# A change to a kernel

A Trainium2 kernel in Tile for eight cores. Each change is traced through the code before it is run; then its result is given, and at the end why.

## The inputs

From the reference program:

~~~python
kernel_name = 'mk_adaln_d1_jaxref_r8_78a280'
~~~

The reference program's inputs, by name, type and shape, before any split over the cores:

~~~text
L0_attn_x: bfloat16 [16, 256, 128]
L0_attn_time_decay: bfloat16 [1, 1, 128]
L0_attn_time_first: bfloat16 [1, 1, 128]
L0_attn_time_mix_k: bfloat16 [1, 1, 128]
L0_attn_time_mix_v: bfloat16 [1, 1, 128]
L0_attn_time_mix_r: bfloat16 [1, 1, 128]
L0_attn_Wk: bfloat16 [128, 128]
L0_attn_Wv: bfloat16 [128, 128]
L0_attn_Wr: bfloat16 [128, 128]
L0_attn_Wo: bfloat16 [128, 128]
L0_ffn_gate_w: bfloat16 [8, 128]
L0_ffn_w1: bfloat16 [8, 512, 128]
L0_ffn_w2: bfloat16 [8, 128, 512]
L0_ffn_w3: bfloat16 [8, 512, 128]
L0_c: bfloat16 [16, 128]
L0_wmod: bfloat16 [128, 768]
~~~

## The kernel

This version passes the check below.

~~~python
from contextlib import ExitStack
import concourse.bass as bass
from concourse.masks import make_identity
from concourse import mybir
F32 = mybir.dt.float32
BF16 = mybir.dt.bfloat16
F16 = mybir.dt.float16
U32 = mybir.dt.uint32
I32 = mybir.dt.int32
ALU = mybir.AluOpType
ACTF = mybir.ActivationFunctionType
AX = mybir.AxisListType
ET = mybir.EngineType
R8 = [list(range(8))]
EIGHT = ("core_a", "core_b", "hbm")
ORDER = """
csx vf1 vf2 st0 rsa0 dum csa csr rsb0 c2h csm c2l modm1 W128 wt0 xh0 moda vf0 W128 xt0 wa0 gt0 mc0 modm2 h0
om1 vf3 st1 wb0 rsa1 wt1 wdx wdm om2 wt2 modc rsb1 wb1 wa1 k0 g2 v0 xh1 g1 mc4 g3 wb2 wa2 gc0 xt1 sp0 dd0 fa10
vf4 h1 fe10 fa20 num fe20 r0 ea20 ea10 g4 k1 sb0 vcp0 ee20 nv0 sp1 dd1 erA0 ee10 f2v0 sa0 gs0 d1a0 d1b0 wos
erB0 fa21 ea11 d20 fa11 fe21 W1280 wot ea21 fe11 v1 f2v1 nu0 rcA0 rcB0 woc ee11 na0 sb1 gbt gt2 yT0 r1 d1a1
sa1 ee21 wo0 erA1 d1b1 gt1 erB1 gbc x20 s20 nu1 W1408 gwt r2a0 nv1 r2b0 d21 na1 rcA1 gwc xh20 rcB1 W1536 xt20
gc1 gc2 yT1 W1024 wo1 h20 A0 tab h2f0 S0 x21 gs1 gate0 A1 s21 R0L R0ma R0mb R0Ln W640 A2 S1 R0D R0Z1 S2 gs2
r2a1 R0ib R0ia R0Z2 R0E R0OH A3 R0X r2b1 W384 A4 R0K1 S3 xh21 xt21 B0 R0T1 S4 h2f1 R0K2 R0T2 h21 R0E1 R0sm
R0rs A5 B1 A6 R0OS S5 R0wt gate1 M0 S6 R1L wb_mm0 A7 wb_c0 wtp0 M1 S7 A8 wb_mm1 R1ma wr0 X01 S8 B2 wb_c1 wtd0
R1Ln P0 A9 R1mb P1 R1ib D0 R1D R1Z1 R1ia R1E A10 B3 S9 D1 R1Z2 A11 R1X X02 S10 M2 B4 D2 R1K1 R1OH A12 R1T1 M3
R1K2 R1T2 S11 C4 R1E1 S12 M4 B5 R1sm R1rs R1OS A13 X03 B6 D3 A14 D4 X05 S13 S14 A15 B7 R1wt M5 C6 wtp1 A16 D5
X04 S15 wr1 wtd1 B8 S16 B9 A17 M7 M8 M6 B10 C9 C10 A18 B11 X06 B12 D6 C11 X07 M12 S17 M10 M11 X100 D7 M9 B13
B14 S18 C13 B15 A19 X105 X111 D8 A20 X103 X115 X117 X114 D9 M15 D10 D11 M13 D12 M14 S20 S19 D13 D14 D15 A21
X101 X104 X102 B16 M16 X107 X110 yb0 A22 S21 S22 B17 B18 A23 M18 X106 C17 D16 B19 ft0 A24 B20 M17 S23 C19 M19
S24 B21 D17 A25 fo0 B22 C20 C22 X112 M21 M20 A26 D18 bc0 B23 S25 B24 B25 D19 A27 D20 M22 M23 D21 X113 D22 C25
S26 S27 D23 A28 B26 M24 yb10 S28 B27 C27 B28 ft10 M26 M25 fo10 M27 C28 A29 S29 A30 B29 X116 B30 S30 bc10 B31
A31 D24 M29 D25 D26 M28 S31 M30 M31 D27 D28 out0 D29 D30 D31 yg11 fo11 bc11 out11 out10
"""
def input_shard_spec():
    return {
        "L0_attn_x": (EIGHT, None, None),
        "L0_c": (EIGHT, None),
        "L0_ffn_w1": (EIGHT, None, None),
        "L0_ffn_w2": (EIGHT, None, None),
        "L0_ffn_w3": (EIGHT, None, None),
    }
def kernel(tc, ins, outs):
    nc = tc.nc
    V, S, G, T, SP = nc.vector, nc.scalar, nc.gpsimd, nc.tensor, nc.sync
    x_in = ins["L0_attn_x"]
    out = outs[0]
    with (
        ExitStack() as wctx,
        tc.sbuf_pool(name="const", bufs=1) as cp,
        tc.sbuf_pool(name="wts", bufs=1) as wp,
        tc.sbuf_pool(name="att", bufs=2) as ap,
        tc.sbuf_pool(name="moe", bufs=14) as mp,
        tc.psum_pool(name="ps", bufs=2) as pp,
        tc.tile_pool(name="dram", bufs=1, space=bass.MemoryType.DRAM) as dp,
        tc.manual_schedule(engines={ET.PE, ET.Activation, ET.DVE, ET.Pool, ET.SP}),
    ):
        NB = {"A": 2, "K": 2, "R": 3, "Y": 1}
        def bank(tag, dt=F32, n=512):
            return pp.tile([128, n], dt, name="ps" + tag, tag=tag, bufs=NB[tag])
        S.preload_act_table_set("natural_log_exp_and_others")
        x = cp.tile([128, 2, 2, 128], BF16, name="x")
        wl = [wp.tile([128, 512], BF16, name=f"wl{m}") for m in range(3)]
        wq = [wp.tile([128, 128], BF16, name=f"wq{m}") for m in range(4)]
        wmod = wp.tile([128, 768], BF16, name="wmod")
        cT = cp.tile([128, 2], BF16, name="cT")
        vec = [cp.tile([128, 1], BF16, name=f"vec{i}") for i in range(5)]
        gw = wp.tile([8, 128], BF16, name="gw")
        VN = ("time_mix_k", "time_mix_v", "time_mix_r", "time_decay", "time_first")
        def ld_x(q, b):
            q.dma_start(out=x[:, b], in_=x_in[b].rearrange("(p j) c -> p j c", j=2))
        def ld_vec(q, i):
            q.dma_start(out=vec[i][:], in_=ins["L0_attn_" + VN[i]].rearrange("a b c -> c (a b)"))
        def ld_up(q, m, n):
            q.dma_start(out=wl[m][:].rearrange("p (j h) -> p j h", j=4), in_=ins[n][0].rearrange("(p j) h -> p j h", j=4))
        def ld_w(q, i):
            q.dma_start(out=wq[i][:], in_=ins["L0_attn_" + ("Wk", "Wv", "Wr", "Wo")[i]][:, :])
        warm = cp.tile([128, 512], BF16, name="warm")
        V.memset(warm[:], 0.0)
        identf = cp.tile([128, 128], F32, name="identf")
        make_identity(nc, identf[:])
        ident = cp.tile([128, 128], BF16, name="ident")
        V.tensor_copy(ident[:], identf[:])
        epst = cp.tile([128, 1], F32, name="epst")
        V.memset(epst[:], 1e-5)
        wall = [wp.tile([128, 8, 512], BF16, name=f"wall{m}") for m in range(3)]
        cw = wctx.enter_context(tc.collective(replica_groups=R8, shared_outs=[wa[:] for wa in wall], sems=3, stream="w"))
        ld_x(SP, 0)
        S.dma_start(out=cT[:], in_=ins["L0_c"].rearrange("b c -> c b"))
        ld_x(SP, 1)
        ld_vec(G, 0)
        ld_w(G, 1)
        ld_w(SP, 0)
        S.dma_start(out=wmod[:], in_=ins["L0_wmod"][:, :])
        ld_w(G, 2)
        ld_up(S, 0, "L0_ffn_w1")
        ld_up(G, 1, "L0_ffn_w3")
        G.dma_start(out=wl[2][:], in_=ins["L0_ffn_w2"][0])
        ld_vec(SP, 1)
        ld_vec(SP, 2)
        ld_vec(SP, 3)
        ld_vec(SP, 4)
        SP.dma_start(out=gw[:], in_=ins["L0_ffn_gate_w"][:, :])
        ld_w(SP, 3)
        nhalf = cp.tile([128, 1], F32, name="nhalf")
        V.memset(nhalf[:], -0.5)
        c38 = cp.tile([128, 1], F32, name="c38")
        V.memset(c38[:], 38.0)
        iotai = cp.tile([128, 8], U32, name="iotai")
        G.iota(iotai[:], pattern=[[1, 8]], base=0, channel_multiplier=0)
        st_ = [{n: ap.tile([128, 257], F32, name=n) for n in ("h", "pr", "sa", "sb")} for _ in range(2)]
        for s in st_:
            for n, v in (("h", 0.0), ("pr", -1e38), ("sa", 0.0), ("sb", 0.0)):
                V.memset(s[n][:, 0:1], v)
        wps = bank("Y")
        def dummy(n, cols=512):
            for _ in range(n):
                T.matmul(wps[:, 0:cols], lhsT=warm[:, 0:128], rhs=warm[:, 0:cols], start=True, stop=True)
        mod = cp.tile([128, 6, 2], F32, name="mod")
        vecf = cp.tile([128, 5], F32, name="vecf")
        wdec = cp.tile([128, 1], F32, name="wdec")
        nu = cp.tile([128, 1], F32, name="nu")
        wA = [wp.tile([128, 128], F32, name=f"wA{i}") for i in range(3)]
        wB = [wp.tile([128, 128], F32, name=f"wB{i}") for i in range(3)]
        def w_a(i):
            wqp = OPS["wqp"]
            S.activation(wA[i][:], wqp[:, i * 128 : (i + 1) * 128], ACTF.Copy, scale=vecf[:, i : i + 1])
        def w_b(i, act):
            wqp = OPS["wqp"]
            if act:
                S.activation(wB[i][:], wqp[:, i * 128 : (i + 1) * 128], ACTF.Copy, scale=om[:, i : i + 1])
                return
            V.tensor_sub(wB[i][:], wqp[:, i * 128 : (i + 1) * 128], wA[i][:])
        def to_f32(i, eng):
            eng.tensor_copy(vecf[:, i : i + 1], vec[i][:])
        def ln_stats(b, src):
            s = st_[b]
            st = ap.tile([128, 2, 6], F32, name="st")
            mv = ap.tile([128, 2, 2], F32, name="mv")
            for j in range(2):
                V.bn_stats(st[:, j], src[:, j])
            for j in range(2):
                V.bn_aggr(mv[:, j], st[:, j])
            s["mv"] = mv
        def ln_rs_a(b, pool_pow=False):
            s = st_[b]
            s["rs"] = rs = ap.tile([128, 2], F32, name="rs")
            if pool_pow:
                G.tensor_scalar_add(rs[:], s["mv"][:, :, 1], 1e-5)
            else:
                S.activation(rs[:], s["mv"][:, :, 1], ACTF.Ln, bias=epst[:])
        def ln_rs_b(b, pool_pow=False):
            rs = st_[b]["rs"]
            if pool_pow:
                G.tensor_tensor(rs[:], rs[:], nhalf[:].to_broadcast([128, 2]), ALU.pow)
            else:
                S.activation(rs[:], rs[:], ACTF.Exp, scale=-0.5)
        def ln_nm(b):
            s = st_[b]
            nm = ap.tile([128, 2], F32, name="nm")
            V.scalar_tensor_tensor(nm[:], s["mv"][:, :, 0], -1.0, s["rs"][:], ALU.mult, ALU.mult)
            s["nm"] = nm
        def ln_xh(b, src, act):
            s = st_[b]
            dst = ap.tile([128, 2, 128], F32, name="xh")
            for j in range(2):
                if act:
                    S.activation(dst[:, j], src[:, j], ACTF.Identity, bias=s["nm"][:, j : j + 1], scale=s["rs"][:, j : j + 1])
                else:
                    V.tensor_scalar(dst[:, j], src[:, j], s["mv"][:, j, 0:1], s["rs"][:, j : j + 1], ALU.subtract, ALU.mult)
            s["xh"] = dst
        H2F_OWN = ()
        def xh_t2(b):
            s = st_[b]
            s["tf"] = bank("A")
            for j in range(2):
                T.transpose(s["tf"][:, j * 128 : (j + 1) * 128], s["xh"][:, j], identf[:])
        def xh_t(b):
            s = st_[b]
            s["tp"] = bank("A")
            for j in range(2):
                T.transpose(s["tp"][:, j * 128 : (j + 1) * 128], s["xh"][:, j], identf[:])
        woT = wp.tile([128, 2, 128], F16, name="woT")
        gg = cp.tile([128, 2, 2], F32, name="gg")
        gwT = wp.tile([128, 8], F32, name="gwT")
        wog = cp.tile([128, 2, 128], F32, name="wog")
        def wo_scale():
            for b in range(2):
                S.activation(wog[:, b], wq[3][:], ACTF.Copy, scale=gg[:, 0, b : b + 1])
        wst, wpt = {}, {}
        def gather_t(m):
            pt = bank("R", BF16, 512)
            for j in range(4):
                src = wl[m][:, j * 128 : (j + 1) * 128] if m < 2 else wl[2][:].rearrange("p (q j) -> p j q", j=4)[:, j]
                T.transpose(pt[:, j * 128 : (j + 1) * 128], src, ident[:])
            wpt[m] = pt
        def gather_c(m, act):
            wst[m] = wp.tile([128, 512], BF16, name=f"wst{m}")
            if act:
                S.copy(wst[m][:], wpt[m][:])
            else:
                V.tensor_copy(wst[m][:], wpt[m][:])
        def gather_s(m):
            inc = cw.remote_dma_broadcast_einops(wall[m][:], wst[m][:], remote_sem=cw.sems[m], repeat="R p f -> S p R f")
            cw.wait_inc(cw.sems[m], inc, acquire=[wall[m][:]])
        x2 = cp.tile([128, 2, 2, 128], F32, name="x2")
        def h_(b):
            s = st_[b]
            S.activation(s["h"][:, 1:257].rearrange("c (p j) -> c j p", j=2), s["tp"][:, 0:256].rearrange("c (j p) -> c j p", j=2),
                         ACTF.Identity, bias=mod[:, 0, b : b + 1], scale=mod[:, 1, b : b + 1])
        def proj(b, i):
            s = st_[b]
            if i == 0:
                s["k"] = bank("K")[:, 0:256]
            elif i == 1:
                s["vr"] = bank("R")
            dst = s["k"] if i == 0 else s["vr"][:, (i - 1) * 256 : i * 256]
            T.matmul(dst, lhsT=wA[i][:], rhs=s["h"][:, 1:257], start=True, stop=False)
            T.matmul(dst, lhsT=wB[i][:], rhs=s["h"][:, 0:256], start=False, stop=True)
        def att(n, dt=F32):
            return ap.tile([128, 256], dt, name=n)
        def scan_p(b):
            s = st_[b]
            V.tensor_tensor_scan(s["pr"][:, 1:257], wdec[:].to_broadcast([128, 256]), s["k"], -1e38, ALU.add, ALU.max)
        def dd(b):
            s = st_[b]
            s["d"] = att("d")
            V.tensor_sub(s["d"][:], s["k"], s["pr"][:, 0:256])
        def v_copy(b):
            s = st_[b]
            s["v"] = att("v")
            S.copy(s["v"][:], s["vr"][:, 0:256])
        def scan_b(b):
            s = st_[b]
            V.tensor_tensor_scan(s["sb"][:, 1:257], s["f1"][:], s["f2"][:], 0.0, ALU.mult, ALU.add)
        def f2v_(b, eng):
            s = st_[b]
            s["f2v"] = att("f2v")
            eng.tensor_mul(s["f2v"][:], s["f2"][:], s["v"][:] if "v" in s else s["vr"][:, 0:256])
        def scan_a(b):
            s = st_[b]
            V.tensor_tensor_scan(s["sa"][:, 1:257], s["f1"][:], s["f2v"][:], 0.0, ALU.mult, ALU.add)
        def den2(b):
            s = st_[b]
            V.scalar_tensor_tensor(s["den"][:], s["er"][:], 1.0, s["den"][:], ALU.add, ALU.mult)
        def nv_(b, eng):
            s = st_[b]
            s["nv"] = att("nv")
            eng.tensor_mul(s["nv"][:], s["e2"][:], s["v"][:] if "v" in s else s["vr"][:, 0:256])
        def num_(b, eng):
            s = st_[b]
            s["num"] = att("num")
            eng.tensor_mul(s["num"][:], s["e1"][:], s["sa"][:, 0:256])
        def num_add(b, eng):
            s = st_[b]
            eng.tensor_add(s["num"][:], s["num"][:], s["nv"][:])
        def yT_(b, eng):
            s = st_[b]
            s["yT"] = att("yT", F16)
            eng.tensor_mul(s["yT"][:], s["num"][:], s["den"][:])
        def wo_mm(b):
            s = st_[b]
            s["po"] = bank("A")
            for j in range(2):
                T.matmul(s["po"][:, j * 128 : (j + 1) * 128], lhsT=s["yT"][:].rearrange("d (p j) -> d j p", j=2)[:, j], rhs=woT[:, b], start=True, stop=True)
        def x2_(b):
            V.tensor_add(x2[:, b], st_[b]["po"][:, 0:256].rearrange("p (j c) -> p j c", j=2), x[:, b])
        def gate(b):
            s = st_[b]
            lp = bank("A")
            for j in range(2):
                T.matmul(lp[:, j * 8 : (j + 1) * 8], lhsT=s["h2f"][:, j * 128 : (j + 1) * 128], rhs=gwT[:], start=True, stop=True)
            s["lp"] = lp
        def route_ops(b):
            s = st_[b]
            sh = [128, 2, 2, 8]
            L, Ln, m8 = (ap.tile([128, 2, 8], F32, name=n) for n in ("L", "Ln", "m8"))
            i8 = ap.tile([128, 2, 8], U32, name="i8")
            D, Z, OH, E, K = (ap.tile(sh, F32, name=n) for n in ("D", "Z", "OH", "E", "K"))
            sm = ap.tile([128, 2, 2], F32, name="sm")
            wt = ap.tile([128, 2, 8], BF16, name="wt")
            s["wt"] = wt
            Lb = L[:].unsqueeze(2).to_broadcast(sh)
            Mb = m8[:, :, 0:2].unsqueeze(3).to_broadcast(sh)
            return {
                "L": lambda: V.tensor_copy(L[:], s["lp"][:, 0:16].rearrange("p (j e) -> p j e", j=2)),
                "ma": lambda: V.max(m8[:, 0], L[:, 0]),
                "mb": lambda: V.max(m8[:, 1], L[:, 1]),
                "D": lambda: V.tensor_sub(D[:], Lb, Mb),
                "E": lambda: V.tensor_scalar(E[:], D[:], 0.0, 0.5, ALU.min, ALU.mult),
                "X": lambda: S.activation(E[:], E[:], ACTF.Tanh),
                "ia": lambda: V.max_index(i8[:, 0], m8[:, 0], L[:, 0]),
                "ib": lambda: V.max_index(i8[:, 1], m8[:, 1], L[:, 1]),
                "Ln": lambda: V.tensor_scalar_mul(Ln[:], L[:], -1.0),
                "Z1": lambda: V.tensor_tensor(Z[:], Ln[:].unsqueeze(2).to_broadcast(sh), Mb, ALU.max),
                "OH": lambda: V.tensor_tensor(OH[:], iotai[:].unsqueeze(1).unsqueeze(1).to_broadcast(sh),
                                              i8[:, :, 0:2].unsqueeze(3).to_broadcast(sh), ALU.is_equal),
                "Z2": lambda: V.scalar_tensor_tensor(Z[:], D[:], 50.0, Z[:], ALU.mult, ALU.add),
                "K1": lambda: V.tensor_scalar(K[:], Z[:], 0.0, None, ALU.is_ge),
                "K2": lambda: V.scalar_tensor_tensor(K[:, :, 1], OH[:, :, 0], 0.0, K[:, :, 1], ALU.is_equal, ALU.mult),
                "T1": lambda: V.tensor_scalar(D[:], E[:], -0.5, 0.5, ALU.mult, ALU.add),
                "T2": lambda: V.reciprocal(D[:], D[:]),
                "E1": lambda: V.scalar_tensor_tensor(E[:], D[:], -1.0, K[:], ALU.add, ALU.mult),
                "sm": lambda: V.reduce_sum(sm[:], E[:], axis=AX.X),
                "rs": lambda: V.reciprocal(sm[:], sm[:]),
                "OS": lambda: V.tensor_tensor(OH[:], OH[:], sm[:].unsqueeze(3).to_broadcast(sh), ALU.mult),
                "wt": lambda: V.tensor_add(wt[:], OH[:, :, 0], OH[:, :, 1]),
            }
        o = cp.tile([128, 2, 2, 128], BF16, name="o")
        og = [wp.tile([128, 8, 256], BF16, name="og0")]
        oh = [wp.tile([64, 8, 256], BF16, name=f"oh{h}") for h in range(2)]
        wtB = [cp.tile([128, 8, 256], BF16, name=f"wtB{b}") for b in range(2)]
        POOL_MULT = (6, 10, 11, 19, 28)
        DVE_XE = ('X00', 'X01', 'X04', 'X06', 'X101', 'X102', 'X104', 'X107', 'X110', 'X112', 'X113')
        NPE = 2
        ACT_WB, ACT_GC = (1, 2), (0,)
        NPOST = 1
        wbs = {}
        def route_mm(i):
            wbs[i] = wb = bank("A")
            for e in range(2):
                for j in range(2):
                    T.matmul(wb[:, e * 256 + j * 128 : e * 256 + (j + 1) * 128],
                             lhsT=st_[0]["wt"][:, j, 2 * i + e : 2 * i + e + 1].to_broadcast([128, 128]), rhs=ident[:], start=True, stop=True)
        def route_c(i):
            S.copy(wtB[0][:, 2 * i : 2 * i + 2], wbs[i][:].rearrange("p (e t) -> p e t", e=2))
        wrs = [ap.tile([8, 256], BF16, name="wr") for _ in range(2)]
        def dram_t(b):
            wbs["t", b] = bank("A", BF16, 512)
            for j in range(2):
                T.transpose(wbs["t", b][0:8, j * 128 : (j + 1) * 128], st_[b]["wt"][:, j], ident[:])
        def dram_c(b):
            V.tensor_copy(wrs[b][:], wbs["t", b][0:8, 0:256])
        def dram_d(b):
            e0 = 2 * NPE if b == 0 else 0
            wd = dp.tile([8, 256], BF16, name=f"wd{b}")
            SP.dma_start(out=wd[e0:8], in_=wrs[b][e0:8])
            SP.dma_start(out=wtB[b][:, e0:8], in_=wd[e0:8].unsqueeze(0).to_broadcast([128, 8 - e0, 256]))
        yacc = {}
        xes = {}
        hsq = {}
        pbs = {}
        sls = {}
        pas = {}
        def tok(t, h):
            return t[:].rearrange("c (j p) -> c j p", j=2)[:, :, h * 64 : (h + 1) * 64]
        def up(tag, w, rhs, e, q, half):
            ps = bank(tag)
            for k in range(4 if half else 2):
                fc = k if half else 2 * q + k
                n = 128 if half else 256
                dst = ps[:, k * n : (k + 1) * n]
                if half:
                    dst = dst.rearrange("f (j p) -> f j p", j=2)
                T.matmul(dst, lhsT=wall[w][:, e, fc * 128 : (fc + 1) * 128], rhs=rhs, start=True, stop=True)
            return ps
        def up_a1(b, e, q):
            h2 = st_[b]["h2"]
            pas[b, e, q] = up("K", 0, tok(h2, q) if b else h2[:], e, q, b)
        def up_a2(b, e, q):
            sl = mp.tile([128, 512], BF16, name="sl")
            S.activation(sl[:], pas[b, e, q][:], ACTF.Silu)
            sls[b, e, q] = sl
        def xe_(b, e, eng):
            xe = mp.tile([128, 256], BF16, name="xe")
            eng.tensor_mul(xe[:], wtB[b][:, e], st_[b]["h2"][:])
            xes[b, e] = xe
        def xe_half(e, h, eng):
            xe = mp.tile([128, 2, 64], BF16, name="xeh", bufs=16)
            eng.tensor_mul(xe[:], wtB[1][:, e].rearrange("c (j p) -> c j p", j=2)[:, :, h * 64 : (h + 1) * 64], tok(st_[1]["h2"], h))
            xes[1, e, h] = xe
        def up_b(b, e, q):
            if b:
                rhs = xes[1, e, q][:]
            else:
                rhs = (st_[0]["h2"] if e < NPOST else xes[0, e])[:]
            pbs[b, e, q] = up("R", 1, rhs, e, q, b)
        def mult(b, e, q, eng):
            pb, sl = pbs[b, e, q], sls[b, e, q]
            hh = mp.tile([128, 512], BF16, name="hh")
            eng.tensor_mul(hh[:], pb[:], sl[:])
            hsq[b, e, q] = hh
        def b_copy(b, e, q):
            bs = mp.tile([128, 512], BF16, name="bs")
            S.copy(bs[:], pbs[b, e, q][:])
            pbs[b, e, q] = bs
        def post_scale(b, e, q):
            hh = hsq[b, e, q]
            h3 = mp.tile([128, 512], BF16, name="h3")
            V.tensor_mul(h3[:].rearrange("p (k t) -> p k t", k=2), hh[:].rearrange("p (k t) -> p k t", k=2),
                         wtB[b][:, e].unsqueeze(1).to_broadcast([128, 2, 256]))
            hsq[b, e, q] = h3
        def down(b, e, q):
            if (e, q) == (0, 0):
                yacc[b] = bank("Y")[:, 0:256]
            for k in range(4 if b else 2):
                fc = k if b else 2 * q + k
                n = 128 if b else 256
                if b and q:
                    T.matmul(yacc[1][:, 128:256], lhsT=hsq[b, e, q][:, k * n : (k + 1) * n],
                             rhs=wall[2][:, e, fc * 128 : (fc + 1) * 128], start=e == 0 and fc == 0, stop=e == 7 and fc == 3)
                    continue
                T.matmul(yacc[b][:, q * 128 : (q + 1) * 128] if b else yacc[b], lhsT=wall[2][:, e, fc * 128 : (fc + 1) * 128],
                         rhs=hsq[b, e, q][:, k * n : (k + 1) * n], start=e == 0 and fc == 0, stop=e == 7 and fc == 3)
        def half_y(h):
            yb = mp.tile([128, 128], BF16, name="ybh")
            S.activation(yb[:], yacc[1][:, h * 128 : (h + 1) * 128], ACTF.Copy, scale=gg[:, 1, 1:2])
            OPS["ybh", h] = yb
        def half_t(h):
            OPS["fph", h] = fp = bank("A", BF16, 512)
            for j in range(2):
                T.transpose(fp[h * 64 : (h + 1) * 64, j * 128 : (j + 1) * 128], OPS["ybh", h][:, j * 64 : (j + 1) * 64], ident[:])
        def half_o(h):
            r = slice(h * 64, (h + 1) * 64)
            V.tensor_add(o[r, 1], OPS["fph", h][r, 0:256].rearrange("p (j c) -> p j c", j=2), x2[r, 1])
        gbB = cp.tile([128, 128], F32, name="gbB")
        def gb_t():
            OPS["gbp"] = gbp = bank("A")
            T.matmul(gbp[:, 0:128], lhsT=gg[:, 1, 1:2].to_broadcast([128, 128]), rhs=identf[:], start=True, stop=True)
        def last_g():
            V.tensor_mul(yacc[1][:, 128:256], yacc[1][:, 128:256], gbB[:])
        def last_o():
            for j in range(2):
                V.tensor_add(o[64:128, 1, j], yacc[1][j * 64 : (j + 1) * 64, 128:256], x2[64:128, 1, j])
        def half_s(h):
            co = OPS["co"]
            inc = co.remote_dma_broadcast_einops(oh[h][:], o[h * 64 : (h + 1) * 64, 1].rearrange("p j c -> p (j c)"), remote_sem=co.sems[h], repeat="R p f -> S p R f")
            co.wait_inc(co.sems[h], inc, acquire=[oh[h][:]])
        def half_out(h):
            SP.dma_start(out=out.rearrange("(r b) (p j) c -> b p r (j c)", b=2, j=2)[1][h * 64 : (h + 1) * 64], in_=oh[h][:])
        def finish1(b):
            yb = mp.tile([128, 256], BF16, name="yb")
            S.activation(yb[:], yacc[b], ACTF.Copy, scale=gg[:, 1, b : b + 1])
            st_[b]["yb"] = yb
        def finish_t(b):
            yb = st_[b]["yb"]
            st_[b]["fp"] = fp = bank("A", BF16, 512)
            for j in range(2):
                T.transpose(fp[:, j * 128 : (j + 1) * 128], yb[:, j * 128 : (j + 1) * 128], ident[:])
        def finish_o(b):
            V.tensor_add(o[:, b], st_[b]["fp"][:, 0:256].rearrange("p (j c) -> p j c", j=2), x2[:, b])
        def finish_s(b):
            with tc.collective(replica_groups=R8, shared_outs=[og[b][:]], sems=1, stream=f"o{b}") as cc:
                inc = cc.remote_dma_broadcast_einops(og[b][:], o[:, b].rearrange("p j c -> p (j c)"), remote_sem=cc.sems[0], repeat="R p f -> S p R f")
                cc.wait_inc(cc.sems[0], inc, acquire=[og[b][:]])
        def finish_out(b):
            SP.dma_start(out=out.rearrange("(r b) (p j) c -> b p r (j c)", b=2, j=2)[b], in_=og[b][:])
        nw = cp.tile([128, 1], F32, name="nw")
        om = cp.tile([128, 3], F32, name="om")
        cs = cp.tile([128, 2], F32, name="cs")
        rc = cp.tile([128, 2], F32, name="rc")
        cs2 = cp.tile([128, 2, 2], BF16, name="cs2")
        gsg = cp.tile([128, 2, 2], F32, name="gsg")
        graw = mod[:, 2:6:3]
        OPS = {}
        def mod_mm(r):
            if r[0] == 0:
                OPS["modp"] = bank("K")[:, 0:12].rearrange("p (i b) -> p i b", i=6)
            modp = OPS["modp"]
            for i in r:
                for hl in range(2):
                    T.matmul(modp[:, i], lhsT=wmod[:, i * 128 : (i + 1) * 128], rhs=cs2[:, hl], start=hl == 0, stop=hl == 1)
        def wd_neg():
            G.tensor_copy(nw[:], wdec[:])
            G.tensor_scalar_mul(wdec[:], wdec[:], -1.0)
        def act_exp(t, scale=1.0):
            S.activation(t[:], t[:], ACTF.Exp, scale=scale)
        def wo_t1():
            OPS["wop"] = wop = bank("A")
            for b in range(2):
                T.transpose(wop[:, b * 128 : (b + 1) * 128], wog[:, b], identf[:])
        def gw_t1():
            OPS["gwp"] = gwp = bank("A", BF16, 512)
            T.transpose(gwp[:, 0:8], gw[:], ident[0:8, 0:8])
        def wqp_t(i):
            if i == 0:
                OPS["wqp"] = bank("A", BF16, 512)
            T.transpose(OPS["wqp"][:, i * 128 : (i + 1) * 128], wq[i][:], ident[:])
        OPS.update({
            "dum": lambda: (dummy(7), dummy(1, 256)),
            "csx": lambda: S.activation(cs[:], cT[:], ACTF.Exp, scale=-1.0),
            "csa": lambda: V.tensor_scalar_add(cs[:], cs[:], 1.0),
            "csr": lambda: V.reciprocal(rc[:], cs[:]),
            "csm": lambda: V.tensor_mul(cs[:], rc[:], cT[:]),
            "c2h": lambda: V.tensor_mul(cs2[:, 0], rc[:], cT[:]),
            "c2l": lambda: V.tensor_sub(cs2[:, 1], cs[:], cs2[:, 0]),
            "modm1": lambda: mod_mm(range(2)),
            "modm2": lambda: mod_mm(range(2, 6)),
            "mc0": lambda: V.tensor_copy(mod[:, 0], OPS["modp"][:, 0]),
            "moda": lambda: V.tensor_scalar_add(mod[:, 1], OPS["modp"][:, 1], 1.0),
            "modc": lambda: V.tensor_copy(mod[:, 2:6], OPS["modp"][:, 2:6]),
            "mc4": lambda: V.tensor_scalar_add(mod[:, 4], mod[:, 4], 1.0),
            "wdx": lambda: S.activation(wdec[:], vecf[:, 3:4], ACTF.Exp),
            "wdm": wd_neg,
            "num": lambda: G.tensor_scalar_mul(nu[:], vecf[:, 4:5], -1.0),
            "g1": lambda: V.tensor_scalar(gsg[:], graw, 0.0, 2.0, ALU.is_ge, ALU.mult),
            "g2": lambda: V.tensor_scalar(gg[:], graw, 0.25, None, ALU.max),
            "g3": lambda: V.scalar_tensor_tensor(gg[:], graw, -1.0, gg[:], ALU.mult, ALU.max),
            "g4": lambda: V.scalar_tensor_tensor(gg[:], gsg[:], -1.0, gg[:], ALU.add, ALU.mult),
            "wos": wo_scale,
            "wot": wo_t1,
            "woc": lambda: S.copy(woT[:], OPS["wop"][:, 0:256].rearrange("p (b c) -> p b c", b=2)),
            "gbt": gb_t,
            "gbc": lambda: S.copy(gbB[:], OPS["gbp"][:, 0:128]),
            "gwt": gw_t1,
            "gwc": lambda: S.copy(gwT[:], OPS["gwp"][:, 0:8]),
            "tab": lambda: S.preload_act_table_set("silu_and_others"),
        })
        for i in range(5):
            OPS[f"vf{i}"] = lambda i=i: to_f32(i, V if i == 0 else G)
        for i in range(3):
            OPS[f"wt{i}"] = lambda i=i: wqp_t(i)
            OPS[f"wa{i}"] = lambda i=i: w_a(i)
            OPS[f"wb{i}"] = lambda i=i: w_b(i, i in ACT_WB)
            OPS[f"om{i}"] = lambda i=i: G.tensor_scalar(om[:, i : i + 1], vecf[:, i : i + 1], -1.0, 1.0, ALU.mult, ALU.add)
            OPS[f"gt{i}"] = lambda i=i: gather_t(i)
            OPS[f"gc{i}"] = lambda i=i: gather_c(i, i in ACT_GC)
            OPS[f"gs{i}"] = lambda i=i: gather_s(i)
        steps = [(0, e, q) for e in range(8) for q in range(2)] + [(1, e, h) for h in range(2) for e in range(8)]
        def batch_ops(b):
            s = st_[b]
            def new(k, dt=F32):
                s[k] = att(k, dt)
                return s[k]
            e_f2v, e_nv, e_nu, e_na, e_d1, e_yT = (
                (G, V, G, G, G, V) if b == 0 else (V, V, G, G, G, V)
            )
            act_xh1, act_ea, act_xh2, pool_r2, exp_rt, act_fa, dve_rc, act_h2f = ((False, False, False, False, False, False, False, False) if b == 0 else (False, False, False, True, False, True, False, True))
            r = {
                "st": lambda: ln_stats(b, x[:, b]),
                "rsa": lambda: ln_rs_a(b),
                "rsb": lambda: ln_rs_b(b),
                "nm": lambda: ln_nm(b),
                "xh": lambda: ln_xh(b, x[:, b], act_xh1),
                "xt": lambda: xh_t(b),
                "h": lambda: h_(b),
                "k": lambda: proj(b, 0),
                "v": lambda: proj(b, 1),
                "r": lambda: proj(b, 2),
                "sp": lambda: scan_p(b),
                "dd": lambda: dd(b),
                "fa1": (lambda: S.activation(new("f1")[:], s["d"][:], ACTF.Relu, bias=nw[:])) if act_fa else lambda: V.tensor_scalar(new("f1")[:], s["d"][:], wdec[:], 0.0, ALU.subtract, ALU.max),
                "fa2": (lambda: S.activation(new("f2")[:], s["d"][:], ACTF.Relu, bias=wdec[:], scale=-1.0)) if act_fa else lambda: V.tensor_scalar(new("f2")[:], s["d"][:], wdec[:], 0.0, ALU.subtract, ALU.min),
                "fe1": lambda: act_exp(s["f1"], -1.0),
                "fe2": lambda: act_exp(s["f2"], -1.0 if act_fa else 1.0),
                "ee1": lambda: act_exp(s["e1"], -1.0),
                "ee2": lambda: act_exp(s["e2"], -1.0 if act_ea else 1.0),
                "erA": lambda: S.activation(new("er")[:], s["vr"][:, 256:512], ACTF.Relu, bias=c38[:]),
                "erB": lambda: S.activation(s["er"][:], s["er"][:], ACTF.Exp, scale=-1.0, bias=c38[:]),
                "vcp": lambda: v_copy(b),
                "sb": lambda: scan_b(b),
                "f2v": lambda: f2v_(b, e_f2v),
                "sa": lambda: scan_a(b),
                "nv": lambda: nv_(b, e_nv),
                "nu": lambda: num_(b, e_nu),
                "na": lambda: num_add(b, e_na),
                "d1a": lambda: e_d1.tensor_mul(new("den")[:], s["e1"][:], s["sb"][:, 0:256]),
                "d1b": lambda: e_d1.tensor_add(s["den"][:], s["den"][:], s["e2"][:]),
                "d2": lambda: den2(b),
                "rcA": lambda: S.activation(s["den"][:], s["den"][:], ACTF.Ln),
                "rcB": (lambda: V.reciprocal(s["den"][:], s["den"][:])) if dve_rc else lambda: act_exp(s["den"], -1.0),
                "yT": lambda: yT_(b, e_yT),
                "wo": lambda: wo_mm(b),
                "x2": lambda: x2_(b),
                "s2": lambda: ln_stats(b, x2[:, b]),
                "r2a": lambda: ln_rs_a(b, pool_r2),
                "r2b": lambda: ln_rs_b(b, pool_r2),
                "nm2": lambda: ln_nm(b),
                "xh2": lambda: ln_xh(b, x2[:, b], act_xh2),
                "xt2": lambda: xh_t(b),
                "xu": lambda: xh_t2(b),
                "h2": lambda: S.activation(ht("h2", BF16)[:], s["tp"][:, 0:256], ACTF.Identity, bias=mod[:, 3, b : b + 1], scale=mod[:, 4, b : b + 1]),
                "h2f": (lambda: S.activation(ht("h2f", F32)[:], s["tf" if b in H2F_OWN else "tp"][:, 0:256], ACTF.Identity, bias=mod[:, 3, b : b + 1], scale=mod[:, 4, b : b + 1])) if act_h2f else lambda: V.tensor_scalar(ht("h2f", F32)[:], s["tf" if b in H2F_OWN else "tp"][:, 0:256], mod[:, 4, b : b + 1], mod[:, 3, b : b + 1], ALU.mult, ALU.add),
                "gate": lambda: gate(b),
                "yb": lambda: finish1(b),
                "ft": lambda: finish_t(b),
                "fo": lambda: finish_o(b),
                "bc": lambda: finish_s(b),
                "out": lambda: finish_out(b),
            }
            def ht(n, dt):
                s[n] = ap.tile([128, 256], dt, name=n)
                return s[n]
            if act_ea:
                r["ea1"] = lambda: S.activation(new("e1")[:], s["d"][:], ACTF.Relu, bias=vecf[:, 4:5])
                r["ea2"] = lambda: S.activation(new("e2")[:], s["d"][:], ACTF.Relu, bias=nu[:], scale=-1.0)
            else:
                r["ea1"] = lambda: V.tensor_scalar(new("e1")[:], s["d"][:], vecf[:, 4:5], 0.0, ALU.add, ALU.max)
                r["ea2"] = lambda: V.tensor_scalar(new("e2")[:], s["d"][:], vecf[:, 4:5], 0.0, ALU.add, ALU.min)
            for k, f in r.items():
                OPS[f"{k}{b}"] = f
            for k, f in route_ops(b).items():
                OPS[f"R{b}{k}"] = f
            for e in range(8 * (b == 0)):
                OPS[f"X{b}{e}"] = lambda e=e: xe_(b, e, V if f"X{b}{e}" in DVE_XE else G)
        for b in range(2):
            batch_ops(b)
        for n, t in enumerate(steps):
            OPS[f"A{n}"] = lambda t=t: up_a1(*t)
            OPS[f"S{n}"] = lambda t=t: up_a2(*t)
            OPS[f"B{n}"] = lambda t=t: up_b(*t)
            OPS[f"C{n}"] = lambda t=t: b_copy(*t)
            OPS[f"M{n}"] = lambda t=t, n=n: mult(*t, G if n in POOL_MULT else V)
            OPS[f"P{n}"] = lambda t=t: post_scale(*t)
            OPS[f"D{n}"] = lambda t=t: down(*t)
        for i in range(NPE):
            OPS[f"wb_mm{i}"] = lambda i=i: route_mm(i)
            OPS[f"wb_c{i}"] = lambda i=i: route_c(i)
        for b in range(2):
            OPS[f"wtp{b}"] = lambda b=b: dram_t(b)
            OPS[f"wr{b}"] = lambda b=b: dram_c(b)
            OPS[f"wtd{b}"] = lambda b=b: dram_d(b)
        for h in range(2):
            OPS[f"yb1{h}"] = lambda h=h: half_y(h)
            OPS[f"ft1{h}"] = lambda h=h: half_t(h)
            OPS[f"fo1{h}"] = lambda h=h: half_o(h)
            OPS[f"bc1{h}"] = lambda h=h: half_s(h)
            OPS[f"out1{h}"] = lambda h=h: half_out(h)
            for e in range(8):
                OPS[f"X1{h}{e}"] = lambda h=h, e=e: xe_half(e, h, V if f"X1{h}{e}" in DVE_XE else G)
        OPS["yg11"] = last_g
        OPS["fo11"] = last_o
        for name in ORDER.split():
            if name[0] == "W":
                dummy(int(name[1:]) // 128, 128)
                continue
            if name == "bc0":
                wctx.close()
            OPS[name]()
            if name == "bc0":
                co = wctx.enter_context(tc.collective(replica_groups=R8, shared_outs=[t[:] for t in oh], sems=2, stream="oh"))
                OPS["co"] = co
        wctx.close()
~~~

## The check

Each version is built for the chip and then run in the instruction-level simulator with its race detector on. The run must end, and the outputs must be finite and agree with the reference within bounds. A version can fail by a data race, a semaphore race, a deadlock, NaN or inf, wrong values, a read of memory that it has not written, or a refusal by the build. The simulator fills memory that was never written with NaN and refuses most reads of bytes that still belong to an earlier tile. Tile gives a tile its slot at its first write; tiles of one tag take their slots in the order in which the code first writes them, while other ready work may be reordered; a deadlock over slots is found when the kernel is built. The race detector takes semaphore waits and drains, with what follows from them, as order. Queue order serves between TensorE's matmuls and transposes, except in the row-tile case below; on another engine it does not order a compute instruction's write after an earlier compute instruction's read, whatever the distance. It also counts as data races, when nothing orders them, two engines on one PSUM bank and 32-partition quadrant, reads included; two matmuls from different row tiles of one tiling mode into one bank and quadrant; and two Pool instructions in which different Q7 cores both read or both write the same 16 partitions, the cores being counted from each operand's start partition. A wait on an engine's compute instruction covers its earlier compute instructions. Most reads of SBUF or PSUM bytes last written under another tensor's name are refused, padding included.

## Change 1, to the kernel above

~~~diff
--- before.py
+++ after.py
@@ -14,22 +14,22 @@
 R8 = [list(range(8))]
 EIGHT = ("core_a", "core_b", "hbm")
 ORDER = """
-csx vf1 vf2 st0 rsa0 dum csa csr rsb0 c2h csm c2l modm1 W128 wt0 xh0 moda vf0 W128 xt0 wa0 gt0 mc0 modm2 h0
-om1 vf3 st1 wb0 rsa1 wt1 wdx wdm om2 wt2 modc rsb1 wb1 wa1 k0 g2 v0 xh1 g1 mc4 g3 wb2 wa2 gc0 xt1 sp0 dd0 fa10
-vf4 h1 fe10 fa20 num fe20 r0 ea20 ea10 g4 k1 sb0 vcp0 ee20 nv0 sp1 dd1 erA0 ee10 f2v0 sa0 gs0 d1a0 d1b0 wos
-erB0 fa21 ea11 d20 fa11 fe21 W1280 wot ea21 fe11 v1 f2v1 nu0 rcA0 rcB0 woc ee11 na0 sb1 gbt gt2 yT0 r1 d1a1
-sa1 ee21 wo0 erA1 d1b1 gt1 erB1 gbc x20 s20 nu1 W1408 gwt r2a0 nv1 r2b0 d21 na1 rcA1 gwc xh20 rcB1 W1536 xt20
-gc1 gc2 yT1 W1024 wo1 h20 A0 tab h2f0 S0 x21 gs1 gate0 A1 s21 R0L R0ma R0mb R0Ln W640 A2 S1 R0D R0Z1 S2 gs2
-r2a1 R0ib R0ia R0Z2 R0E R0OH A3 R0X r2b1 W384 A4 R0K1 S3 xh21 xt21 B0 R0T1 S4 h2f1 R0K2 R0T2 h21 R0E1 R0sm
-R0rs A5 B1 A6 R0OS S5 R0wt gate1 M0 S6 R1L wb_mm0 A7 wb_c0 wtp0 M1 S7 A8 wb_mm1 R1ma wr0 X01 S8 B2 wb_c1 wtd0
-R1Ln P0 A9 R1mb P1 R1ib D0 R1D R1Z1 R1ia R1E A10 B3 S9 D1 R1Z2 A11 R1X X02 S10 M2 B4 D2 R1K1 R1OH A12 R1T1 M3
-R1K2 R1T2 S11 C4 R1E1 S12 M4 B5 R1sm R1rs R1OS A13 X03 B6 D3 A14 D4 X05 S13 S14 A15 B7 R1wt M5 C6 wtp1 A16 D5
-X04 S15 wr1 wtd1 B8 S16 B9 A17 M7 M8 M6 B10 C9 C10 A18 B11 X06 B12 D6 C11 X07 M12 S17 M10 M11 X100 D7 M9 B13
-B14 S18 C13 B15 A19 X105 X111 D8 A20 X103 X115 X117 X114 D9 M15 D10 D11 M13 D12 M14 S20 S19 D13 D14 D15 A21
-X101 X104 X102 B16 M16 X107 X110 yb0 A22 S21 S22 B17 B18 A23 M18 X106 C17 D16 B19 ft0 A24 B20 M17 S23 C19 M19
-S24 B21 D17 A25 fo0 B22 C20 C22 X112 M21 M20 A26 D18 bc0 B23 S25 B24 B25 D19 A27 D20 M22 M23 D21 X113 D22 C25
-S26 S27 D23 A28 B26 M24 yb10 S28 B27 C27 B28 ft10 M26 M25 fo10 M27 C28 A29 S29 A30 B29 X116 B30 S30 bc10 B31
-A31 D24 M29 D25 D26 M28 S31 M30 M31 D27 D28 out0 D29 D30 D31 yg11 fo11 bc11 out11 out10
+dum csx vf2 om2 vf3 vf1 st0 csa csr c2h csm rsa0 rsb0 c2l modm1 xh0 moda vf0 mc0 W128 wt0 wa0 W128 xt0 st1 wb0
+h0 modm2 wt1 rsa1 wdx wt2 k0 om1 wdm gt0 rsb1 wa2 wb2 xh1 wb1 wa1 xt1 gc0 sp0 modc g2 dd0 v0 h1 vf4 fa10 vcp0
+fa20 g1 g3 ea10 g4 k1 fe10 ea20 fe20 ee10 sb0 r0 gwt sp1 wos ee20 f2v0 erA0 gwc dd1 v1 erB0 fa21 fa11 fe21 wot
+gt1 d1a0 nv0 sa0 d1b0 gs0 nu0 d20 ea11 ea21 na0 fe11 rcA0 f2v1 sb1 mc4 rcB0 woc ee11 yT0 W1536 r1 d1a1 wo0
+ee21 sa1 gc1 erA1 gbt x20 erB1 s20 gs1 nv1 r2a0 r2b0 d1b1 W2048 gt2 d21 xh20 nu1 gc2 W640 xt20 gbc xu0 rcA1
+na1 rcB1 h20 yT1 h2f0 tab W768 wo1 A0 S0 x21 A1 s21 r2a1 gate0 r2b1 R0L R0ma A2 R0mb W384 A3 S1 R0Ln R0ia B0
+R0ib R0D B1 R0Z1 R0E R0Z2 S2 R0OH R0X R0K1 S3 xh21 gs2 A4 S4 W512 xt21 A5 h2f1 R0T1 R0K2 R0T2 A6 S5 h21 M0
+R0E1 R0sm gate1 A7 R0rs R0OS R1L R0wt R1mb R1ma R1Ln S6 A8 wb_mm0 wtp0 R1ib S7 A9 R1D M1 wb_c0 R1E R1Z1 wr0
+X01 A10 S8 S9 wb_mm1 wb_c1 P0 R1Z2 P1 B2 A11 D0 B3 A12 R1ia D1 M2 X02 R1X D2 B4 R1T1 S10 S11 wtd0 R1K1 R1OH
+R1T2 S12 A13 A14 C4 R1K2 M3 A15 B5 D3 X03 S13 R1E1 R1sm S14 R1rs R1OS B6 X05 S15 R1wt C6 wtp1 A16 A17 M5 wr1
+M4 S16 S17 X04 B7 A18 M7 wtd1 D4 B8 M8 D5 B9 A19 M6 A20 B10 D6 C9 S18 B11 X06 M10 C11 D7 M9 X07 D8 B12 A21 B13
+S20 S19 C13 D9 S21 D10 X101 A22 M11 M12 B14 C14 B15 X110 A23 M13 D11 X100 M15 S22 D12 M14 X103 B16 A24 S23 B17
+D13 M17 X117 C16 X112 X102 X111 D14 S24 X114 X116 X104 B18 X106 X115 D15 M16 C18 yb0 A25 X105 B19 A26 B20 D16
+ft0 C19 C20 B21 A27 B22 C21 D17 M18 M19 X107 fo0 C22 D18 M21 S27 X113 M20 bc0 S26 M22 D19 B23 D20 B24 M23 D21
+S25 D22 B25 M24 D23 C25 B26 A28 A29 yb10 B27 S28 D24 M26 S29 B28 M27 M25 C28 ft10 A30 B29 M28 S30 A31 D25 B30
+S31 D26 fo10 M29 B31 out0 D27 bc10 M30 D28 D29 D30 M31 D31 yg11 fo11 num bc11 out11 out10
 """
 def input_shard_spec():
     return {
@@ -54,7 +54,7 @@
         tc.tile_pool(name="dram", bufs=1, space=bass.MemoryType.DRAM) as dp,
         tc.manual_schedule(engines={ET.PE, ET.Activation, ET.DVE, ET.Pool, ET.SP}),
     ):
-        NB = {"A": 2, "K": 2, "R": 3, "Y": 1}
+        NB = {"A": 2, "K": 3, "R": 2, "Y": 1}
         def bank(tag, dt=F32, n=512):
             return pp.tile([128, n], dt, name="ps" + tag, tag=tag, bufs=NB[tag])
         S.preload_act_table_set("natural_log_exp_and_others")
@@ -168,7 +168,7 @@
                 else:
                     V.tensor_scalar(dst[:, j], src[:, j], s["mv"][:, j, 0:1], s["rs"][:, j : j + 1], ALU.subtract, ALU.mult)
             s["xh"] = dst
-        H2F_OWN = ()
+        H2F_OWN = (0,)
         def xh_t2(b):
             s = st_[b]
             s["tf"] = bank("A")
@@ -309,10 +309,10 @@
         og = [wp.tile([128, 8, 256], BF16, name="og0")]
         oh = [wp.tile([64, 8, 256], BF16, name=f"oh{h}") for h in range(2)]
         wtB = [cp.tile([128, 8, 256], BF16, name=f"wtB{b}") for b in range(2)]
-        POOL_MULT = (6, 10, 11, 19, 28)
-        DVE_XE = ('X00', 'X01', 'X04', 'X06', 'X101', 'X102', 'X104', 'X107', 'X110', 'X112', 'X113')
+        POOL_MULT = (9, 20, 28)
+        DVE_XE = ('X00', 'X01', 'X04', 'X06', 'X07', 'X100', 'X103', 'X107', 'X115', 'X117')
         NPE = 2
-        ACT_WB, ACT_GC = (1, 2), (0,)
+        ACT_WB, ACT_GC = (1, 2), (0, 1)
         NPOST = 1
         wbs = {}
         def route_mm(i):
~~~

### Trace

1. The hunks, in order.
   - ORDER is rewritten. It touches every PSUM tag (A, K, R, Y), all `att` and `moe` slots, and the issue order on TensorE, ScalarE, VectorE and Pool. `xu0` is new, and `num` moves to near the end.
   - NB: K goes from 2 to 3 and R from 3 to 2.
   - `H2F_OWN = (0,)`: `h2f0` reads `s["tf"]`, a new A tile.
   - POOL_MULT becomes (9, 20, 28), and DVE_XE is a new list.
   - ACT_GC becomes (0, 1), so `gc1` copies on ScalarE.

2. Bank total. A 2 + K 3 + R 2 + Y 1 = 8 banks of 2 KiB, which the Trainium skill's PSUM page gives as the whole of a partition. It fits exactly.

3. Does R survive with two slots? The tiles in order are gt0, v0, v1, gt1, gt2, B0 to B31.
   - `v1` follows `gc0`, so gt0's slot is free.
   - `gt1` needs vr0 released. vr0 is read by `vcp0` and `erA0`, and both stand before `gt1`. `f2v0` and `nv0` read `s["v"]`, since `vcp0` comes earlier.
   - `gt2` follows `gc1` and `nv1` (the last reader of vr1).
   - B0 and B1 follow `gc2`.

4. The B tiles, released by M (DVE read) or C (copy).
   - `M0 ... M1 ... B2 ... B3 ... M2 ... B4 ... C4 ... M3 ... B5`: never more than two live.
   - `B6 ... C6 ... M5 ... B7`, then `M7 B8 M8 B9 B10 C9 B11`: at B11 only 10 is live.
   - `M10 C11 B12 B13`, `C13 M12 B14 C14 B15 M15 B16 B17`, `M17 C16 B18 C18 B19 B20`, `C19 C20 B21 B22`, `C21 C22 B23 B24 M23 B25`.
   - `M24 C25 B26 B27 M26 B28 M27 C28 B29 M28`: C28 has already freed 28 by `B29`.
   - `B30 M29 B31`: live 30, 31.
   Each new tile finds a slot whose last reader is written earlier.

5. K with three slots: modp, k0, k1, A0 to A31. `A0` takes a slot after `modc`; A1 and A2 come after `dd0` and `dd1`. `A3` follows S0, with 1, 2, 3 live. `A8 S7 A9 A10` has 8, 9, 10 live, then `S8 S9 A11`. `A13 A14 A15` are three live after S12. `A18 A19 A20` are three, and S18 precedes `A21`. `A25 A26 A27` follow S24. S27, S26 and S25 precede `A28`. No cycle.

6. A with two slots: wqp, tp0, tp1, gwp, wop, po0, gbp, tp0', tf0, po1, lp0, tp1', lp1, wb0, t0, wb1, t1, fp0, fp10.
   - `xt1` comes after `h0`, and wqp's last reader `wa1` stands just before it. `gwt` follows `h1`, and `gwc` precedes `wot`.
   - `woc` precedes `wo0`, and `gbt` leaves po0 and gbp live. `x20` frees po0 before `xt20`. `xt20 gbc xu0` frees gbp before tf0 is first written.
   - `h20` and `h2f0` precede `wo1`.
   - `wb_mm0 wtp0` come after `R1L`, and `wb_c0` and `wr0` come before `wb_mm1`.
   The new tile therefore raises no slot cycle.

7. Is `tf0` written before it is read? `xu0` calls `xh_t2(0)`, which writes columns 0:256 through two transposes of `s["xh"]` from `xh20`. `h2f0` reads exactly 0:256. `xh21` takes the slot of `xh1`, already read by `xt1`, so `xh20`'s bytes are not replaced. For b = 1 the test `b in H2F_OWN` is false and `tp` is read.

8. Y has one slot. Every W dummy (the last is `W512`) precedes `D0`. `yb0` precedes `D16`. Does `D24`, with start=True, clear the bits of the first half's open group? D16 to D23 all precede it, so that group is finished; start clears bits, not data. `yb10` also stands before D24, a same-tensor access that Tile orders. D24 to D31 run in order.

9. Pool and PSUM. GpSimd cannot touch PSUM. M9, M20 and M28 run there; `C9`, `C20` and `C28` stand before them, and `b_copy` replaces `pbs` with the SBUF `bs`. The moved former Pool multiplies (6, 10, 11, 19) go to DVE, which may read one PSUM input. `gc1` on ScalarE reads PSUM and writes SBUF, legal. The xe products are SBUF only, and every operand starts at partition 0, so core assignments agree.

10. Moved reads in the attention part.
   - `vf2 om2` and `vf1 ... om1` precede `wb2` and `wb1`; `wa0` precedes `wb0`.
   - `modc g2 ... g1 g3 ... g4` gives gg and gsg before `wos`. `mc4` comes after `modc` and before `h20`.
   - `wdx` and `wdm` precede `sp0`, and `vf4` precedes `ea10`.
   - `fe11 ... f2v1 sb1`, `d1b1 ... d21`, and `nu1 ... na1 rcB1 yT1` are all in order.
   Could the late `num` leave `nu` unwritten? `nu` is read only under `act_ea`, False for both batches.

11. Routing and FFN.
   - Z2 reads D before T1 overwrites it, for b = 0 and b = 1; `R1ia` and `R1ib` precede `R1OH`.
   - `wb_c0` precedes X01 and P0; `wb_c1` precedes X02 and X03; `wtd0` precedes X04; `wtd1` precedes X100.
   - Each X precedes its B (X02 before B4, X07 before B14, X107 before B23, X117 before B31). Each M has its S (S25 before M25, S31 before M31).

12. Activation tables. The Ln and Exp calls (`rcB1` the last) precede `tab`. `r2a1` and `r2b1` run on Pool. After `tab` only Silu, Tanh, Copy, Identity remain. Whether Tanh sits in the Silu set does not hinge on this diff: R0X followed `tab` before too.

13. Collectives. `gs0`, `gs1`, `gs2` follow their copies and precede `D0`; all precede `wctx.close()` at `bc0`. `out0` now stands before `bc10`, but it waits only on bc0's data, which every core sends earlier in the same order. The inside of `wait_inc` is not printed.

14. Weighing. Every slot wait points to an earlier place in the single order, and each dependency has its producer before it. The riskiest new access is `h2f0` reading `tf`, closed by `xt20 gbc xu0` together with `x20` earlier. The R tag at two slots is next, closed by the M and C placement of step 4. The forecast is a pass.

Verdict before the run: it passes the check (chance of passing: 90 in 100).

### Result

The version passed the check.

## Why change 1 passed

A near version deadlocked:

~~~text
concourse.bass_interp.DeadlockException: Deadlock detected!
Tile psA_332 (needed by I-333, InstMatmult from kernel.py::181) is waiting for a slot of tag 'A' of pool 'ps' (bufs=2); all of that tag's slots are held by psA_271, psA_330.
If the tiles on a line above must be live at the same time, raise bufs= for their tag or give some of them another tag.
Core 0, ins I-334, InstMatmult from kernel.py::181 deadlocked waiting for instruction I-333, InstMatmult from kernel.py::181 to start in instruction I-334
Core 0, ins I-335, InstActivation from kernel.py::208 deadlocked waiting for instruction I-333, InstMatmult from kernel.py::181 to complete in instruction I-335
[cut]
~~~

From that version to this one:

~~~diff
--- before.py
+++ after.py
@@ -15,20 +15,20 @@
 EIGHT = ("core_a", "core_b", "hbm")
 ORDER = """
-dum csx st0 vf2 vf3 rsa0 rsb0 vf1 csa csr c2h csm c2l modm1 W128 wt0 xh0 moda mc0 W128 xt0 modm2 gt0 om2 vf0
-wa0 h0 st1 rsa1 wdx wb0 wt1 wt2 modc vf4 om1 wdm rsb1 xh1 g2 g1 wb2 wb1 k0 wa1 gc0 gwt xt1 h1 gwc sp0 g3 dd0
-wa2 fa20 v0 vcp0 fe20 fa10 k1 g4 ea10 ea20 r0 fe10 ee10 ee20 wos erA0 sb0 sp1 nv0 gt1 f2v0 erB0 d1a0 wot d1b0
-v1 dd1 sa0 ea21 d20 gs0 mc4 ea11 nu0 fa21 fa11 fe21 fe11 rcA0 rcB0 woc ee11 f2v1 ee21 W1408 r1 sb1 na0 yT0 wo0
-sa1 x20 s20 erA1 gc1 d1a1 d1b1 erB1 r2a0 r2b0 nv1 gs1 d21 W1280 gt2 xh20 gbt nu1 na1 gbc rcA1 rcB1 gc2 W1280
-xt20 xu0 h20 yT1 W768 wo1 h2f0 A0 x21 tab gate0 A1 s21 S0 S1 R0L R0mb R0ma A2 R0Ln R0ib W384 A3 R0D S2 R0Z1
-R0ia R0E R0Z2 r2a1 R0OH A4 A5 R0K1 B0 r2b1 gs2 xh21 R0X R0T1 R0K2 R0T2 M0 R0E1 xt21 R0sm S3 R0rs S4 A6 B1 R0OS
-h2f1 gate1 R1L A7 h21 S5 R0wt R1mb S6 R1ma M1 R1Ln R1ib R1ia wb_mm0 wtp0 A8 A9 R1Z1 R1D wr0 S7 wb_c0 S8 X01
-A10 S9 wb_mm1 wb_c1 B2 P0 R1Z2 B3 R1E P1 R1X M2 D0 X02 A11 X03 S10 S11 D1 R1T1 A12 D2 R1K1 R1OH R1T2 B4 A13
-S12 R1K2 wtd0 M3 R1E1 A14 R1sm R1rs C4 R1OS S13 S14 A15 B5 R1wt D3 B6 wtp1 A16 M5 X05 wr1 M4 A17 wtd1 B7 S15
-X04 C6 A18 M7 D4 B8 S16 S17 D5 B9 A19 M8 M6 A20 B10 X06 S18 C9 D6 S19 B11 A21 D7 C11 M10 S21 X07 M9 B12 D8 M12
-M11 B13 S20 C13 D9 D10 M13 X100 B14 A22 B15 X101 C14 M15 A23 D11 D12 B16 A24 D13 X115 M14 X107 X103 S22 B17
-X114 X110 X102 S23 C16 M17 X105 M16 D14 B18 D15 S24 X104 A25 X117 B19 X106 X113 C18 A26 B20 yb0 C19 D16 ft0
-C20 B21 C21 A27 B22 D17 M19 M18 fo0 D18 M20 C22 X116 X111 M21 S26 B23 D19 M22 S27 S25 X112 bc0 M23 B24 M24 D20
-D21 D22 B25 D23 B26 A28 M26 C25 A29 yb10 B27 ft10 B28 D24 S28 A30 S29 C28 M27 B29 M28 M25 A31 fo10 S30 D25 B30
-S31 D26 M29 B31 D27 D28 bc10 out0 D29 M30 D30 M31 D31 num yg11 fo11 bc11 out11 out10
+dum csx vf2 om2 vf3 vf1 st0 csa csr c2h csm rsa0 rsb0 c2l modm1 xh0 moda vf0 mc0 W128 wt0 wa0 W128 xt0 st1 wb0
+h0 modm2 wt1 rsa1 wdx wt2 k0 om1 wdm gt0 rsb1 wa2 wb2 xh1 wb1 wa1 xt1 gc0 sp0 modc g2 dd0 v0 h1 vf4 fa10 vcp0
+fa20 g1 g3 ea10 g4 k1 fe10 ea20 fe20 ee10 sb0 r0 gwt sp1 wos ee20 f2v0 erA0 gwc dd1 v1 erB0 fa21 fa11 fe21 wot
+gt1 d1a0 nv0 sa0 d1b0 gs0 nu0 d20 ea11 ea21 na0 fe11 rcA0 f2v1 sb1 mc4 rcB0 woc ee11 yT0 W1536 r1 d1a1 wo0
+ee21 sa1 gc1 erA1 gbt x20 erB1 s20 gs1 nv1 r2a0 r2b0 d1b1 W2048 gt2 d21 xh20 nu1 gc2 W640 xt20 gbc xu0 rcA1
+na1 rcB1 h20 yT1 h2f0 tab W768 wo1 A0 S0 x21 A1 s21 r2a1 gate0 r2b1 R0L R0ma A2 R0mb W384 A3 S1 R0Ln R0ia B0
+R0ib R0D B1 R0Z1 R0E R0Z2 S2 R0OH R0X R0K1 S3 xh21 gs2 A4 S4 W512 xt21 A5 h2f1 R0T1 R0K2 R0T2 A6 S5 h21 M0
+R0E1 R0sm gate1 A7 R0rs R0OS R1L R0wt R1mb R1ma R1Ln S6 A8 wb_mm0 wtp0 R1ib S7 A9 R1D M1 wb_c0 R1E R1Z1 wr0
+X01 A10 S8 S9 wb_mm1 wb_c1 P0 R1Z2 P1 B2 A11 D0 B3 A12 R1ia D1 M2 X02 R1X D2 B4 R1T1 S10 S11 wtd0 R1K1 R1OH
+R1T2 S12 A13 A14 C4 R1K2 M3 A15 B5 D3 X03 S13 R1E1 R1sm S14 R1rs R1OS B6 X05 S15 R1wt C6 wtp1 A16 A17 M5 wr1
+M4 S16 S17 X04 B7 A18 M7 wtd1 D4 B8 M8 D5 B9 A19 M6 A20 B10 D6 C9 S18 B11 X06 M10 C11 D7 M9 X07 D8 B12 A21 B13
+S20 S19 C13 D9 S21 D10 X101 A22 M11 M12 B14 C14 B15 X110 A23 M13 D11 X100 M15 S22 D12 M14 X103 B16 A24 S23 B17
+D13 M17 X117 C16 X112 X102 X111 D14 S24 X114 X116 X104 B18 X106 X115 D15 M16 C18 yb0 A25 X105 B19 A26 B20 D16
+ft0 C19 C20 B21 A27 B22 C21 D17 M18 M19 X107 fo0 C22 D18 M21 S27 X113 M20 bc0 S26 M22 D19 B23 D20 B24 M23 D21
+S25 D22 B25 M24 D23 C25 B26 A28 A29 yb10 B27 S28 D24 M26 S29 B28 M27 M25 C28 ft10 A30 B29 M28 S30 A31 D25 B30
+S31 D26 fo10 M29 B31 out0 D27 bc10 M30 D28 D29 D30 M31 D31 yg11 fo11 num bc11 out11 out10
 """
 def input_shard_spec():
~~~

The tight spot is tag A with two slots at `xt1`, while `wqp`, three transposes in one bank, may still be live. This version orders `wa2 wb2 xh1 wb1 wa1 xt1`, so the last readers of `wqp` stand before `xt1`. `h0` has also released the tile of `xt0`, and `gwt` comes only after `h1`.

The near version has `gwt xt1 h1 gwc` and puts `wa2` after `dd0`. There `wqp` and the bank of `gwt` hold both slots. Their last readers, `wa2` and `gwc`, are ScalarE instructions that stand behind `h1`, and `h1` waits for the transposes of `xt1`. That is a cycle.

The message fits. psA_332 is needed by I-333, held out by psA_271 and psA_330, and I-334 and the activation I-335 wait on I-333. The message names no tile, but by the line numbers of the diffs line 181 is the transpose in `xh_t` and line 208 the activation in `h_`. Of the two `xh_t` calls that feed `h_`, only `xt1` finds both slots of tag A taken, so 271 is `wqp`, 330 the `gwt` tile and I-335 the `h1` activation.

The deciding rule comes from the message and the code: a tile needs a free slot of its tag, and the order is manual per engine (`tc.manual_schedule`).

The changed banks (K 3, R 2) and the new `tf` tile hold because each release stands earlier in ORDER.

The trace in hindsight. The forecast was right. Step 6 decided it, with "wqp's last reader `wa1` stands just before it" and the placement of `gwt` after `h1`: exactly the point at which the near version closes a cycle. Recounting the R, K and A tiles, the Y order, the X and M dependencies and the bank sum of 8 finds the same figures. Step 13 left the inside of `wait_inc` open. It is settled that the call only declares a count and holds no engine, so `out0` waits through `acquire=` alone. Step 12 left the Tanh table set unseen, and the pass shows no fault there in the simulator; chip behaviour is not run.

To carry over. When a manual order moves first writes of a tag with few slots, check for each new tile that the last reader of some held tile does not stand, on the same in-order engine, behind an instruction that needs the new tile.
